# A change to a kernel

A Trainium2 kernel in raw Bass. Each change is traced through the code before it is run; then its result is given, and at the end why.

## The inputs

From the reference program:

~~~python
kernel_name = 'mk_hybrid_d1_jaxref_r8_f02bd1'
~~~

The reference program's inputs, by name, type and shape:

~~~text
L0_attn_a_x: float32 [16, 256, 128]
L0_attn_a_fwd_in_proj_w: float32 [512, 128]
L0_attn_a_fwd_conv_w: float32 [256, 4]
L0_attn_a_fwd_conv_b: float32 [256]
L0_attn_a_fwd_x_proj_w: float32 [40, 256]
L0_attn_a_fwd_dt_proj_w: float32 [256, 8]
L0_attn_a_fwd_dt_proj_b: float32 [256]
L0_attn_a_fwd_A_log: float32 [256, 16]
L0_attn_a_fwd_D: float32 [256]
L0_attn_a_fwd_out_proj_w: float32 [128, 256]
L0_attn_a_bwd_in_proj_w: float32 [512, 128]
L0_attn_a_bwd_conv_w: float32 [256, 4]
L0_attn_a_bwd_conv_b: float32 [256]
L0_attn_a_bwd_x_proj_w: float32 [40, 256]
L0_attn_a_bwd_dt_proj_w: float32 [256, 8]
L0_attn_a_bwd_dt_proj_b: float32 [256]
L0_attn_a_bwd_A_log: float32 [256, 16]
L0_attn_a_bwd_D: float32 [256]
L0_attn_a_bwd_out_proj_w: float32 [128, 256]
L0_attn_a_ln_gamma: float32 [128]
L0_attn_a_ln_beta: float32 [128]
L0_attn_b_ln1_g: float32 [128]
L0_attn_b_ln1_b: float32 [128]
L0_attn_b_ln2_g: float32 [128]
L0_attn_b_ln2_b: float32 [128]
L0_attn_b_att_time_mix: float32 [1, 1, 128]
L0_attn_b_att_combined_mix: float32 [1, 1, 128]
L0_attn_b_time_decay: float32 [128]
L0_attn_b_time_first: float32 [128]
L0_attn_b_Wk: float32 [128, 128]
L0_attn_b_Wv: float32 [128, 128]
L0_attn_b_Wr: float32 [128, 128]
L0_attn_b_Wo: float32 [128, 128]
L0_attn_b_ffn_time_mix: float32 [1, 1, 128]
L0_attn_b_ffn_combined_mix: float32 [1, 1, 128]
L0_attn_b_Fk: float32 [512, 128]
L0_attn_b_Fv: float32 [128, 512]
L0_attn_b_Fr: float32 [128, 128]
L0_ffn_gate_weight: float32 [8, 128]
L0_ffn_ln_gamma: float32 [128]
L0_ffn_ln_beta: float32 [128]
L0_ffn_wi: float32 [8, 128, 512]
L0_ffn_wo: float32 [8, 512, 128]
L0_ffn_conf_w1: float32 [64, 128]
L0_ffn_conf_b1: float32 [64]
L0_ffn_conf_w2: float32 [1, 64]
L0_ffn_conf_b2: float32 [1]
L0_ffn_comp_w: float32 [1, 128]
L0_ffn_comp_b: float32 [1]
~~~

## The kernel

This version passes the check below. Parts that the changes do not touch are left out, as marked.

~~~python
from contextlib import ExitStack
import concourse.bass as bass
from concourse import mybir
F32 = mybir.dt.float32
BF16 = mybir.dt.bfloat16
I32 = mybir.dt.int32
ALU = mybir.AluOpType
ACT = mybir.ActivationFunctionType
AX = mybir.AxisListType
P = 128
BATCH, T, D = 16, 256, 128
NTOK = BATCH * T
TILES = NTOK // P
GROUPS = 8
TG = TILES // GROUPS
QUARTERS = 4
TQ = TILES // QUARTERS
# ... lines 18 to 23 left out
CHUNKS = BATCH // CB
# ... lines 25 to 43 left out
EXPERTS, CAP, FF = 8, 256, 512
# ... lines 45 to 50 stand in the diff
        "D_f0", "D_f1", "D_b0", "D_b1", "ffn_g", "ffn_b", "ln1_g", "ln1_b", "ln2_g", "ln2_b",
        "att_tm", "att_cm", "ffn_tm", "ffn_cm", "decay", "first", "lo_mask", "hi_mask"]
# ... lines 53 to 60 stand in the diff
        sems = {}
        def sem(name):
            if name not in sems:
                sems[name] = ctx.enter_context(nc.semaphore(name))
# ... lines 65 to 71 stand in the diff
        wo = sb("wo", [P, EXPERTS, FT, D])
        w_misc = sb("w_misc", [P, 5120])
# ... lines 74 to 93 stand in the diff
        outproj = w_misc[:, 3488:4000].rearrange("p (r h n) -> p r h n", r=2, h=HALVES)
# ... lines 95 to 98 left out
        spare = [v[:].rearrange("p a b -> p (a b)") if len(v.shape) == 3 else v[:].rearrange("p a b c -> p (a b c)")
# ... lines 100 to 110 left out
        X = [PS[:, 0:2, :], PS[:, 2:4, :]]
        CB1 = PS[:, 4, :]
        G = PS[:, 5, :]
        Y = PS[:, 6:8, :]
        yo = tokn
        def flat(ap):
# ... lines 117 to 132 stand in the diff
        rS = work[:, 3 * NTOK:4 * NTOK]
        wsq = w_misc[:, 0:640].rearrange("p (w n) -> p w n", w=5)
# ... lines 135 to 141 stand in the diff
        out_dram = out.rearrange("b t d -> (b t) d").rearrange("(q t p) d -> q p t d", q=QUARTERS, p=P)
        SETUP = 15
# ... lines 144 to 166 stand in the diff
                                     scale=col("ffn_g"), bias=col("ffn_b")).then_inc(sem(f"e{f}_dT"), 1)
            for e in range(EXPERTS):
# ... lines 169 to 172 left out
                nc.scalar.activation(hT[:, e % 2].rearrange("p i c -> p (i c)"), flat(PS[:, b:b + 2, :]),
                                     ACT.Gelu).then_inc(sem(f"e{f}_gelu"), 1)
# ... lines 175 to 215 stand in the diff
                last.then_inc(sem(f"e{f}_o"), 1)
            pe.wait_ge(sem("wi_in"), 16)
            for e in range(EXPERTS):
                pe.wait_ge(sem(f"e{f}_dT"), e // 2 + 1)
                if e >= 2:
                    pe.wait_ge(sem(f"e{f}_gelu"), e - 1)
                for i in range(FT):
                    last = mm(PS[:, 4 + 2 * (e % 2) + i // 2, CAP * (i % 2):CAP * (i % 2) + CAP],
                              wi[:, e, P * i:P * i + P], dispT[:, CAP * e:CAP * e + CAP], start=True, stop=True)
                last.then_inc(sem(f"e{f}_h"), 1)
# ... lines 226 to 231 stand in the diff
                dve.wait_ge(sem(f"{name}_xm0"), g + 1)
                link(nc.vector.scalar_tensor_tensor(out=xg, in0=xT[:, 2 * g:2 * g + 2, PAD - 1:PAD - 1 + T],
                                                    scalar=prev_w, in1=xg, op0=ALU.mult, op1=ALU.add))
                nc.vector.scalar_tensor_tensor(out=xg, in0=xT[:, 2 * g:2 * g + 2, PAD + 1:PAD + 1 + T],
# ... lines 236 to 320 stand in the diff
                if g % 2 == 0:
                    pe.wait_ge(sem(ready), g // 2 + 1)
                if g >= 2:
                    pe.wait_ge(sem(f"{name}_out"), g - 1)
# ... lines 325 to 327 left out
        def act_turn(act, name, scale, bias):
            for g in range(GROUPS):
                act.wait_ge(sem(f"{name}_in"), g + 1)
                nc.scalar.activation(xT[:, 2 * g:2 * g + 2, PAD:PAD + T],
                                     PS[:, g % 2, :].rearrange("p (b t) -> p b t", b=2), ACT.Identity,
                                     scale=scale, bias=bias).then_inc(sem(f"{name}_out"), 1)
# ... lines 334 to 384 left out
                pe.wait_ge(sem("m_gfree"), number)
# ... lines 386 to 430 left out
        def act_bank(act, u, task):
# ... lines 432 to 442 left out
                    act.wait_ge(sem("m_gfree"), task_number(u, ("back", h, 1)) + 1)
                nc.scalar.activation(sz[:, v % 2, task[1], b], G, ACT.Copy).then_inc(sem("m_gfree"), 1)
            elif kind == "conv":
                nc.scalar.activation(xc[:, v % 2, task[1], b], G, ACT.Identity,
                                     bias=col(f"conv_b_{d}{task[1]}")).then_inc(sem("m_gfree"), 1)
# ... lines 448 to 450 left out
                nc.scalar.activation(raw[:, b], G[0:BC + RANK], ACT.Copy).then_inc(sem("m_gfree"), 1)
            elif kind == "dt":
                h = task[1]
                bias = col(f"dt_b_{d}{h}")
                if v >= 1 and q == 0:
                    act.wait_ge(sem("m_ysum"), STEPS * (v - 1) + STATE * h + 1)
                nc.scalar.activation(aux[h][:, b], G, ACT.Abs, bias=bias)
# ... lines 458 to 465 stand in the diff
            nc.scalar.activation(t2, t2, ACT.Silu).then_inc(sem(done), 1)
# ... lines 467 to 485 left out
            act.wait_ge(sem("m_gfree"), task_number(v - 1 + h, ("dt", h, 1)) + 1)
# ... lines 487 to 490 left out
        def dve_bank(dve, u, task):
            number = task_number(u, task)
            kind, q = task[0], task[-1]
            if kind == "back":
# ... lines 495 to 498 left out
                nc.vector.tensor_tensor(yg[:, h, block512(q)], G, sz[:, w % 2, h, block512(q)], ALU.mult).then_inc(
                    sem("m_gfree"), 1)
# ... lines 501 to 508 stand in the diff
            pool.wait_ge(sem("m_dt"), 2 * v + h + 1)
            if v >= 2:
                pool.wait_ge(sem("m_g"), task_number(v - 1, ("back", h, 1)) + 1)
            nc.gpsimd.tensor_tensor(du[:, v % 2, h], dt[:, v % 2, h], xc[:, v % 2, h], ALU.mult).then_inc(
# ... lines 513 to 515 left out
                dve.wait_ge(sem("m_gfree"), task_number(v - 1, ("xp", 1)) + 1)
# ... lines 517 to 529 left out
        def _(sp):
# ... lines 531 to 533 left out
            for dst, src in (
# ... lines 535 to 537 left out
                (xproj[:, 0], xproj_in[:, 0]), (xproj[:, 1], xproj_in[:, 1]),
# ... lines 539 to 547 stand in the diff
                sp.dma_start(x[:, TQ * q:TQ * q + TQ, :], x_dram[q]).then_inc(sem(f"x_back{q}"), 16)
            sp.wait_ge(sem("m_ysum"), STEPS * UNITS)
            for q in (2, 3):
                sp.dma_start(x[:, TQ * q:TQ * q + TQ, :], x_dram[q]).then_inc(sem(f"x_back{q}"), 16)
# ... lines 552 to 558 left out
            for q in range(QUARTERS):
                sp.wait_ge(sem("e1_x"), q + 1)
                sp.dma_start(out_dram[q], x[:, TQ * q:TQ * q + TQ, :]).then_inc(sem("stored"), 16)
# ... lines 562 to 577 stand in the diff
                    s = STEPS * u + k
# ... lines 579 to 588 left out
                    if k in (8, 16) and u == UNITS - 1:
# ... lines 590 to 610 stand in the diff
                        pool.wait_ge(sem("b_sig"), 1)
# ... lines 612 to 625 stand in the diff
            flat_a = acols[:].rearrange("p r h n -> p (r h n)")
            nc.scalar.activation(flat_a, flat_a, ACT.Exp).then_inc(sem("a_exp"), 1)
# ... lines 628 to 672 left out
                        act_dx(act, u + 1, 0)
# ... lines 674 to 683 stand in the diff
            nc.scalar.activation(small[:, 3:4], small[:, 2:3], ACT.Exp, scale=-1.0)
            nc.scalar.activation(small[:, 4:5], col("first"), ACT.Exp).then_inc(sem("b_ed"), 1)
            for g in range(GROUPS):
                act.wait_ge(sem("t3_out"), g + 1)
                nc.scalar.activation(xm[:, 512 * g:512 * g + 512].rearrange("p (b t) -> p b t", b=2),
                                     xT[:, 2 * g:2 * g + 2, PAD:PAD + T], ACT.Copy,
                                     scale=col("att_tm")).then_inc(sem("b_xm0"), 1)
            for g in range(GROUPS):
# ... lines 692 to 695 left out
                nc.scalar.activation(kS[:, sl], kS[:, sl], ACT.Exp).then_inc(sem("b_exp"), 1)
            act.wait_ge(sem("b_rcopy"), GROUPS)
            nc.scalar.activation(rS, rS, ACT.Sigmoid).then_inc(sem("b_sig"), 1)
            for g in range(GROUPS):
# ... lines 700 to 706 stand in the diff
                nc.scalar.activation(xm[:, 512 * g:512 * g + 512].rearrange("p (b t) -> p b t", b=2),
                                     xT[:, 2 * g:2 * g + 2, PAD:PAD + T], ACT.Copy,
                                     scale=col("ffn_tm")).then_inc(sem("c_xm0"), 1)
# ... lines 710 to 722 left out
        def _(pe):
# ... lines 724 to 765 left out
            for g in range(GROUPS):
                pe.wait_ge(sem("b_sy"), g + 1)
                if g >= 2:
                    pe.wait_ge(sem("b_x2"), g - 1)
                for i in range(TG):
                    t0 = PAD + P * (i % 2)
                    dst = PS[:, g % 2, D * i:D * i + D]
                    mm(dst, xT[:, 2 * g + i // 2, t0:t0 + P], ident[:], start=True, stop=False)
                    last = mm(dst, kvS[:, 512 * g + P * i:512 * g + P * i + P], wsq[:, 3, :], start=False, stop=True)
                last.then_inc(sem("b_att"), 1)
            pe_turn(pe, "t4", tokn, "n4_out")
            for g in range(GROUPS):
                pe.wait_ge(sem("c_xm"), g + 1)
                if g == 0:
                    pe.wait_ge(sem("t4_out"), GROUPS)
                    pe.wait_ge(sem("b_rcopy"), GROUPS)
# ... lines 782 to 804 left out
        def _(dve):
            chain = [0]
            def link(ins):
# ... lines 808 to 820 stand in the diff
                last = nc.vector.tensor_tensor(convw[:, rev], convw[:, rev], w1, ALU.mult)
            last.then_inc(sem("m_weights"), 1)
            dve.wait_ge(sem("n0_out"), QUARTERS)
# ... lines 824 to 831 left out
            for u in range(UNITS):
# ... lines 833 to 839 left out
                for k in range(STEPS):
# ... lines 841 to 856 left out
                    nc.vector.tensor_tensor_scan(hs[:, s % 3, way], dA[s % 3][:, way], xk[:, way], 0.0,
                                                 ALU.mult, ALU.add).then_inc(sem("m_scan"), 1)
# ... lines 859 to 883 stand in the diff
                link(nc.vector.scalar_tensor_tensor(out=mix[:, 2 * i:2 * i + 1], in0=col(cm), scalar=col("lo_mask"),
# ... lines 885 to 890 left out
            for g in range(GROUPS):
# ... lines 892 to 896 left out
                nc.vector.tensor_tensor(kvS[:, sl], PS[:, 2 + g % 2, :], kS[:, sl], ALU.mult).then_inc(
# ... lines 898 to 904 stand in the diff
                nc.vector.tensor_tensor_scan(a3[:, sl], ed, kvS[:, sl], 0.0, ALU.mult, ALU.add)
# ... lines 906 to 915 left out
            for g in range(GROUPS):
# ... lines 917 to 924 stand in the diff
                nc.vector.tensor_tensor(k2[:, g % 2, 2:4], k2[:, g % 2, 2:4], k2[:, g % 2, 2:4],
                                        ALU.mult).then_inc(sem("b_sqv"), 1)
                dve.wait_ge(sem("b_gate"), g + 1)
                xg = x[:, TG * g:TG * g + TG, :].rearrange("p t d -> p (t d)")
                link(nc.vector.tensor_tensor(sg[:, g % 2, :], sg[:, g % 2, :], PS[:, 4, :], ALU.mult))
# ... lines 930 to 936 stand in the diff
# ... lines 937 to 955 left out
# ... lines 956 to 962 stand in the diff
# ... lines 963 to 969 left out
        "outproj_in": np.stack([w[A + d + "out_proj_w"].T.reshape(HALVES, P, D).transpose(1, 0, 2) for d in dirs],
                               axis=1),
# ... lines 972 to 989 left out
~~~

## The check

Each version is built for the chip and then run in the instruction-level simulator with its race detector on. The run must end, and the outputs must be finite and agree with the reference within bounds. A version can fail by a data race, a semaphore race, a deadlock, NaN or inf, wrong values, a read of memory that it has not written, or a refusal by the build. The simulator fills memory that was never written with NaN and refuses most reads of bytes that still belong to an earlier tile.

## Change 1, to the kernel above

~~~diff
--- before.py
+++ after.py
@@ -45,6 +45,8 @@
 FT = FF // P
 SLOTS = EXPERTS * CAP
 STILES = SLOTS // P
+SE = CAP // P
+ROW = D + 2
 CLAMP = 60.0
 EPS = 1e-5
 COLS = ["conv_b_f0", "conv_b_f1", "conv_b_b0", "conv_b_b1", "dt_b_f0", "dt_b_f1", "dt_b_b0", "dt_b_b1",
@@ -53,8 +55,8 @@
 COL = {n: i for i, n in enumerate(COLS)}
 def layer(nc, x_in, cols_in, alog_in, rows_in, conv_in, inproj_in, xproj_in, dtproj_in, outproj_in, wsq_in,
           fk_in, fv_in, gate_in, wi_in, wo_in, ident_in, sel_in, tri_in, route_in, out):
-    dispatched = nc.dram_tensor("dispatched", (SLOTS + NTOK, D), F32, kind="Internal").ap()
-    expert_rows = nc.dram_tensor("expert_rows", (SLOTS, D), F32, kind="Internal").ap()
+    dispatched = [nc.dram_tensor(f"dispatched{f}", (SLOTS + NTOK, ROW), F32, kind="Internal").ap() for f in range(2)]
+    combined = [nc.dram_tensor(f"combined{f}", (SLOTS + NTOK, D), F32, kind="Internal").ap() for f in range(2)]
     with ExitStack() as ctx:
         def sb(name, shape, dt=F32):
             return ctx.enter_context(nc.sbuf_tensor(name, shape, dt))
@@ -65,7 +67,8 @@
             return sems[name]
         x = sb("x", [P, TILES, D])
         r = sb("r", [P, TILES, D])
-        tokn = sb("tokn", [P, TILES, D])
+        rows_out = sb("rows_out", [P, TILES, ROW])
+        tokn = rows_out[:, :, 0:D]
         xT = sb("xT", [P, BATCH, TP])
         work = sb("work", [P, 4 * NTOK])
         wi = sb("wi", [P, EXPERTS, FF])
@@ -74,20 +77,23 @@
         sel = sb("sel", [96, 2 * STATE, P], BF16)
         ident = sb("ident", [P, P])
         tri = sb("tri", [P, 2, P], BF16)
-        route = sb("route", [P, EXPERTS + 1 + TILES])
+        route = sb("route", [P, EXPERTS + 2 * TILES + STILES])
         cols = sb("cols", [P, len(COLS)])
         rows = sb("rows", [P, 2, D])
         acols = sb("acols", [P, 2, HALVES, STATE])
         gateT = sb("gateT", [P, EXPERTS])
-        small = sb("small", [P, 16])
+        small = sb("small", [P, 9])
         stats = sb("stats", [P, TILES, 6])
         mv = sb("mv", [P, TILES, 2])
-        sd = sb("sd", [P, TILES])
-        rstd = sb("rstd", [P, TILES])
+        var = sb("var", [P, 2, TILES])
+        rstd = sb("rstd", [P, 2, TILES])
+        shift = sb("shift", [P, 2, TILES])
+        minus_half = sb("minus_half", [P, 2, TQ])
         PS = ctx.enter_context(nc.psum_tensor("PS", [P, 8, 512], F32))
-        ecol, negone = small[:, 0:1], small[:, 1:2]
         def col(name):
             return cols[:, COL[name]:COL[name] + 1]
+        def tiles_of(q):
+            return slice(TQ * q, TQ * q + TQ)
         inproj = w_misc[:, 0:1024].rearrange("p (r n) -> p r n", r=2)
         convw = w_misc[:, 1024:3072].rearrange("p (r k n) -> p r k n", r=2, k=TAPS)
         xproj = w_misc[:, 3072:3488].rearrange("p (r h n) -> p r h n", r=2, h=HALVES)
@@ -117,16 +123,15 @@
             return ap.rearrange("p a n -> p (a n)")
         eo = work[:, 0:2048].rearrange("p (s d) -> p s d", s=STILES)
         dispT = work[:, 2048:4096]
-        rowsin = work[:, 4096:6144].rearrange("p (s d) -> p s d", s=STILES)
-        hT = work[:, 6144:8192].rearrange("p (b i c) -> p b i c", b=2, i=FT)
-        tokT = work[:, 8192:9216].rearrange("p (b t) -> p b t", b=2)
-        rt = [work[:, 9216 + 256 * i:9472 + 256 * i].rearrange("p (t e) -> p t e", e=EXPERTS) for i in range(8)]
-        rs = [work[:, 11264 + 32 * i:11296 + 32 * i] for i in range(12)]
+        hT = work[:, 4096:6144].rearrange("p (b i c) -> p b i c", b=2, i=FT)
+        tokT = work[:, 6144:7168].rearrange("p (b t) -> p b t", b=2)
+        slot_rows = work[:, 7168:7168 + STILES * ROW].rearrange("p (s d) -> p s d", s=STILES)
+        rt = [work[:, 9728 + 64 * i:9792 + 64 * i].rearrange("p (t e) -> p t e", e=EXPERTS) for i in range(8)]
+        rs = [work[:, 11264 + 8 * i:11272 + 8 * i] for i in range(12)]
+        got = r
         onehot = sb("onehot", [P, TILES, EXPERTS], BF16)
         put_at = sb("put_at", [P, TILES], I32)
-        get_at = sb("get_at", [P, TILES], I32)
-        weight = sb("weight", [P, TILES])
-        ones = sb("ones", [P, TILES])
+        back_at = sb("back_at", [P, STILES], I32)
         xm = work[:, 0:NTOK]
         kS = work[:, NTOK:2 * NTOK]
         kvS = work[:, 2 * NTOK:3 * NTOK]
@@ -135,7 +140,6 @@
         fk = w_misc[:, 640:1152]
         fv = w_misc[:, 1152:1664].rearrange("p (i n) -> p i n", i=FT)
         edT = w_misc[:, 1664:1664 + CT].rearrange("p (b t) -> p b t", b=CB)
-        a_s, b_s = r, tokn
         k2 = work[:, NTOK:2 * NTOK].rearrange("p (b i t) -> p b i t", b=2, i=FT)
         sg = work[:, 2 * NTOK:2 * NTOK + 1024].rearrange("p (b t) -> p b t", b=2)
         x_dram = x_in.rearrange("(q t p) d -> q p t d", q=QUARTERS, p=P)
@@ -144,23 +148,35 @@
         block = ctx.enter_context(nc.Block())
         def sp_experts(sp, f):
             sp.wait_ge(sem(f"e{f}_put"), 16 * TILES)
-            sp.dma_start(rowsin, dispatched[0:SLOTS, :].rearrange("(s p) d -> p s d", p=P)).then_inc(
-                sem(f"e{f}_rows"), 16)
-            for e in range(EXPERTS):
-                sp.wait_ge(sem(f"e{f}_eo"), e + 1)
-                sp.dma_start(expert_rows[CAP * e:CAP * e + CAP, :].rearrange("(s p) d -> p s d", p=P),
-                             eo[:, 2 * e:2 * e + 2, :]).then_inc(sem(f"e{f}_stored"), 16)
+            for g in range(4):
+                n = EXPERTS // 4
+                src = dispatched[f][CAP * n * g:CAP * n * (g + 1), :].rearrange("(e p i) d -> p e i d", e=n, i=SE)
+                sp.dma_start(slot_rows[:, SE * n * g:SE * n * (g + 1), :].rearrange("p (e i) d -> p e i d", e=n),
+                             src).then_inc(sem(f"e{f}_rows{g}"), 16)
+            sp.wait_ge(sem(f"e{f}_back"), 16 * STILES)
+            src = combined[f][SLOTS:SLOTS + NTOK, :].rearrange("(t p) d -> p t d", p=P)
+            for q in range(QUARTERS):
+                sp.dma_start(got[:, tiles_of(q), :], src[:, tiles_of(q), :]).then_inc(sem(f"e{f}_got{q}"), 16)
         def act_experts(act, f):
-            act_norm(act, f"e{f}a")
-            act_norm(act, f"e{f}b")
-            for g in range(GROUPS):
-                act.wait_ge(sem(f"e{f}_turned"), g + 1)
-                if g >= 2:
-                    act.wait_ge(sem(f"e{f}_logit"), g - 1)
-                nc.scalar.activation(tokT[:, g % 2, :], PS[:, g % 2, :], ACT.Identity, scale=col("ffn_g"),
-                                     bias=col("ffn_b")).then_inc(sem(f"e{f}_tokT"), 1)
-            act.wait_ge(sem(f"e{f}_sub"), 1)
-            nc.scalar.activation(rt[1], rt[0], ACT.Exp).then_inc(sem(f"e{f}_prob"), 1)
+            for i in range(QUARTERS + 2):
+                if f == 0 and i < QUARTERS:
+                    act.wait_ge(sem("n1_shift"), i + 1)
+                    for j in range(TQ * i, TQ * i + TQ):
+                        last = nc.scalar.activation(yo[:, j, :], yo[:, j, :], ACT.Identity,
+                                                    scale=rstd[:, 0, j:j + 1], bias=shift[:, 0, j:j + 1])
+                    last.then_inc(sem("n1_unit"), 1)
+                if 0 <= i - 1 < QUARTERS:
+                    for g in (2 * i - 2, 2 * i - 1):
+                        act.wait_ge(sem(f"e{f}_turned"), g + 1)
+                        if g >= 2:
+                            act.wait_ge(sem(f"e{f}_logit"), g - 1)
+                        nc.scalar.activation(tokT[:, g % 2, :], PS[:, g % 2, :], ACT.Identity, scale=col("ffn_g"),
+                                             bias=col("ffn_b")).then_inc(sem(f"e{f}_tokT"), 1)
+                if 0 <= i - 2:
+                    act.wait_ge(sem(f"e{f}_sub"), i - 1)
+                    if i >= 4:
+                        act.wait_ge(sem(f"e{f}_den"), i - 3)
+                    nc.scalar.activation(rt[2 + i % 2], rt[i % 2], ACT.Exp).then_inc(sem(f"e{f}_prob"), 1)
             for g in range(STILES // TG):
                 act.wait_ge(sem(f"e{f}_din"), g + 1)
                 nc.scalar.activation(dispT[:, 512 * g:512 * g + 512], PS[:, g % 2, :], ACT.Identity,
@@ -175,41 +191,49 @@
         def pe_experts(pe, f):
             mm = nc.tensor.matmul
             L = PS[:, 2, 0:TILES * EXPERTS].rearrange("p (t e) -> p t e", e=EXPERTS)
-            def logits(g):
-                pe.wait_ge(sem(f"e{f}_tokT"), g + 1)
-                for i in range(TG):
-                    last = mm(L[:, TG * g + i, :], tokT[:, g % 2, P * i:P * i + P], gateT[:], start=True, stop=True)
-                last.then_inc(sem(f"e{f}_logit"), 1)
-            for g in range(GROUPS):
-                if g % 2 == 0:
-                    pe.wait_ge(sem(f"e{f}b_out"), g // 2 + 1)
-                if g >= 2:
-                    pe.wait_ge(sem(f"e{f}_tokT"), g - 1)
-                for i in range(TG):
-                    last = nc.tensor.transpose(PS[:, g % 2, D * i:D * i + D], tokn[:, TG * g + i, :], ident[:])
-                last.then_inc(sem(f"e{f}_turned"), 1)
-                if g >= 1:
-                    logits(g - 1)
-            logits(GROUPS - 1)
-            pe.wait_ge(sem(f"e{f}_onehot"), 1)
-            oh = onehot[:].rearrange("p t e -> p (t e)")
-            mm(PS[:, 3, 0:256], tri[:, 0, :], oh, start=True, stop=True)
-            mm(PS[:, 3, 256:512], tri[:, 1, :], oh, start=True, stop=True).then_inc(sem(f"e{f}_counts"), 1)
-            pe.wait_ge(sem(f"e{f}_rows"), 16)
+            earlier = PS[:, 3, 0:TILES * EXPERTS].rearrange("p (t e) -> p t e", e=EXPERTS)
+            def counts(q):
+                pe.wait_ge(sem(f"e{f}_onehot"), q + 1)
+                mm(earlier[:, tiles_of(q), :], tri[:, 0, :], onehot[:, tiles_of(q), :], start=True, stop=False)
+                for j in range(TQ * q + TQ - 1):
+                    to = slice(max(j + 1, TQ * q), TQ * q + TQ)
+                    last = mm(earlier[:, to, :], tri[:, 1, :],
+                              onehot[:, j:j + 1, :].broadcast_to([P, to.stop - to.start, EXPERTS]), start=False,
+                              stop=(j == TQ * q + TQ - 2))
+                last.then_inc(sem(f"e{f}_counts"), 1)
+            for q in range(QUARTERS + 1):
+                if q < QUARTERS:
+                    pe.wait_ge(sem(f"e{f}_out"), q + 1)
+                    for g in (2 * q, 2 * q + 1):
+                        if g >= 2:
+                            pe.wait_ge(sem(f"e{f}_tokT"), g - 1)
+                        for i in range(TG):
+                            last = nc.tensor.transpose(PS[:, g % 2, D * i:D * i + D], tokn[:, TG * g + i, :],
+                                                       ident[:])
+                        last.then_inc(sem(f"e{f}_turned"), 1)
+                    for g in (2 * q, 2 * q + 1):
+                        pe.wait_ge(sem(f"e{f}_tokT"), g + 1)
+                        for i in range(TG):
+                            last = mm(L[:, TG * g + i, :], tokT[:, g % 2, P * i:P * i + P], gateT[:], start=True,
+                                      stop=True)
+                        last.then_inc(sem(f"e{f}_logit"), 1)
+                if q >= 1:
+                    counts(q - 1)
             for g in range(STILES // TG):
+                pe.wait_ge(sem(f"e{f}_rows{g}"), 16)
                 if g >= 2:
                     pe.wait_ge(sem(f"e{f}_dT"), g - 1)
                 for i in range(TG):
-                    last = nc.tensor.transpose(PS[:, g % 2, D * i:D * i + D], rowsin[:, TG * g + i, :], ident[:])
+                    last = nc.tensor.transpose(PS[:, g % 2, D * i:D * i + D], slot_rows[:, TG * g + i, 0:D], ident[:])
                 last.then_inc(sem(f"e{f}_din"), 1)
             def second(e):
                 pe.wait_ge(sem(f"e{f}_gelu"), e + 1)
                 if e == 0:
                     pe.wait_ge(sem("wo_in"), 16)
-                    pe.wait_ge(sem(f"e{f}_index"), 1)
+                    pe.wait_ge(sem(f"e{f}_index"), QUARTERS)
                 if e >= 2:
                     pe.wait_ge(sem(f"e{f}_eo"), e - 1)
-                for s in range(2):
+                for s in range(SE):
                     for i in range(FT):
                         last = mm(PS[:, 2 + e % 2, D * s:D * s + D], hT[:, e % 2, i, P * s:P * s + P],
                                   wo[:, e, i, :], start=(i == 0), stop=(i == FT - 1))
@@ -226,6 +250,27 @@
                 if e >= 1:
                     second(e - 1)
             second(EXPERTS - 1)
+        def pool_experts(pool, f):
+            for i in range(QUARTERS + 3):
+                if f == 0 and i < QUARTERS:
+                    pool.wait_ge(sem("n1_unit"), i + 1)
+                    nc.gpsimd.tensor_tensor(yo[:, tiles_of(i), :], yo[:, tiles_of(i), :],
+                                            rows[:, 0:1, :].broadcast_to([P, TQ, D]), ALU.mult).then_inc(
+                        sem("n1_gamma"), 1)
+                if i < QUARTERS:
+                    pool_rstd(pool, f"e{f}", i, slice(0, 2))
+                if 0 <= i - 3:
+                    pool.wait_ge(sem(f"e{f}_index"), i - 2)
+                    for j in range(TQ * (i - 3), TQ * (i - 2)):
+                        nc.gpsimd.indirect_dma_start(
+                            out=dispatched[f], out_offset=bass.IndirectOffsetOnAxis(ap=put_at[:, j:j + 1], axis=0),
+                            in_=rows_out[:, j, :], in_offset=None).then_inc(sem(f"e{f}_put"), 16)
+            for e in range(EXPERTS):
+                pool.wait_ge(sem(f"e{f}_eo"), e + 1)
+                for s in range(SE * e, SE * e + SE):
+                    nc.gpsimd.indirect_dma_start(
+                        out=combined[f], out_offset=bass.IndirectOffsetOnAxis(ap=back_at[:, s:s + 1], axis=0),
+                        in_=eo[:, s, :], in_offset=None).then_inc(sem(f"e{f}_back"), 16)
         def dve_mix(dve, link, name, prev_w, next_w):
             for g in range(GROUPS):
                 xg = xm[:, 512 * g:512 * g + 512].rearrange("p (b t) -> p b t", b=2)
@@ -236,85 +281,109 @@
                                                scalar=next_w, in1=xg, op0=ALU.mult, op1=ALU.add).then_inc(
                     sem(f"{name}_xm"), 1)
         def dve_experts(dve, link, f):
-            dve_norm_stats(dve, link, f"e{f}a", x)
-            dve_norm_apply(dve, link, f"e{f}a", x, r)
-            dve_norm_stats(dve, link, f"e{f}b", r)
-            dve_norm_apply(dve, link, f"e{f}b", r, tokn)
             L = PS[:, 2, 0:256].rearrange("p (t e) -> p t e", e=EXPERTS)
-            pre = PS[:, 3, 0:256].rearrange("p (t e) -> p t e", e=EXPERTS)
-            tot = PS[:, 3, 256:512].rearrange("p (t e) -> p t e", e=EXPERTS)
-            mx, mx2, rank, keep, slot, den = rs[0:6]
-            own = route[:, EXPERTS + 1:EXPERTS + 1 + TILES]
+            earlier = PS[:, 3, 0:256].rearrange("p (t e) -> p t e", e=EXPERTS)
+            mx, rank, keep, t1, t2, t3, t4, t5 = rs[2:10]
+            token = route[:, EXPERTS:EXPERTS + TILES]
+            own = route[:, EXPERTS + TILES:EXPERTS + 2 * TILES]
+            pri = route[:, 0:EXPERTS].rearrange("p (t e) -> p t e", t=1).broadcast_to([P, TQ, EXPERTS])
             def per_expert(v):
-                return v.rearrange("p (t e) -> p t e", e=1).broadcast_to([P, TILES, EXPERTS])
-            dve.wait_ge(sem(f"e{f}_logit"), GROUPS)
-            link(nc.vector.tensor_reduce(mx, L, AX.X, ALU.max))
-            nc.vector.tensor_tensor(rt[0], L, per_expert(mx), ALU.subtract).then_inc(sem(f"e{f}_sub"), 1)
-            dve.wait_ge(sem(f"e{f}_sub"), 1)
-            pri = route[:, 0:EXPERTS].rearrange("p (t e) -> p t e", t=1).broadcast_to([P, TILES, EXPERTS])
-            link(nc.vector.scalar_tensor_tensor(out=rt[2], in0=rt[0], scalar=0.0, in1=pri, op0=ALU.is_ge,
-                                                op1=ALU.mult))
-            link(nc.vector.tensor_reduce(mx2, rt[2], AX.X, ALU.max))
-            nc.vector.tensor_tensor(onehot[:], rt[2], per_expert(mx2), ALU.is_equal).then_inc(sem(f"e{f}_onehot"), 1)
-            dve.wait_ge(sem(f"e{f}_onehot"), 1)
-            dve.wait_ge(sem(f"e{f}_prob"), 1)
-            link(nc.vector.tensor_reduce(den, rt[1], AX.X, ALU.add))
-            nc.vector.reciprocal(weight[:], den)
-            dve.wait_ge(sem("ones"), 1)
-            dve.wait_ge(sem(f"e{f}_counts"), 1)
-            nc.vector.memset(rt[4][:, 0:1, :], 0.0)
-            link(nc.vector.tensor_copy(rt[3], tot))
-            for e in range(EXPERTS):
-                last = nc.vector.tensor_tensor_scan(rt[4][:, 1:TILES, e], ones[:, 1:TILES], rt[3][:, 0:TILES - 1, e],
-                                                    0.0, ALU.mult, ALU.add)
+                return v.rearrange("p (t e) -> p t e", e=1).broadcast_to([P, TQ, EXPERTS])
+            def choose(q):
+                qs = tiles_of(q)
+                sub, first = rt[q % 2], rs[q % 2]
+                dve.wait_ge(sem(f"e{f}_logit"), 2 * q + 2)
+                link(nc.vector.tensor_reduce(mx, L[:, qs, :], AX.X, ALU.max))
+                if q >= 2:
+                    dve.wait_ge(sem(f"e{f}_prob"), q - 1)
+                nc.vector.tensor_tensor(sub, L[:, qs, :], per_expert(mx), ALU.subtract).then_inc(sem(f"e{f}_sub"), 1)
+                dve.wait_ge(sem(f"e{f}_sub"), q + 1)
+                link(nc.vector.scalar_tensor_tensor(out=rt[4], in0=sub, scalar=0.0, in1=pri, op0=ALU.is_ge,
+                                                    op1=ALU.mult))
+                link(nc.vector.tensor_reduce(first, rt[4], AX.X, ALU.max))
+                nc.vector.tensor_tensor(onehot[:, qs, :], rt[4], per_expert(first), ALU.is_equal).then_inc(
+                    sem(f"e{f}_onehot"), 1)
+            def place(q):
+                qs = tiles_of(q)
+                first = rs[q % 2]
+                dve.wait_ge(sem(f"e{f}_onehot"), q + 1)
+                dve.wait_ge(sem(f"e{f}_counts"), q + 1)
+                link(nc.vector.tensor_tensor(rt[5], earlier[:, qs, :], onehot[:, qs, :], ALU.mult))
+                link(nc.vector.tensor_reduce(rank, rt[5], AX.X, ALU.add))
+                nc.vector.tensor_scalar(keep, rank, float(CAP), None, ALU.is_lt)
+                link(nc.vector.scalar_tensor_tensor(out=t1, in0=first, scalar=-float(CAP), in1=rank, op0=ALU.mult,
+                                                    op1=ALU.add))
+                link(nc.vector.tensor_tensor(t2, t1, token[:, qs], ALU.subtract))
+                link(nc.vector.tensor_tensor(t3, t2, keep, ALU.mult))
+                link(nc.vector.tensor_tensor(t4, t3, own[:, qs], ALU.add))
+                nc.vector.tensor_copy(put_at[:, qs], t4)
+                dve.wait_ge(sem(f"e{f}_prob"), q + 1)
+                nc.vector.tensor_reduce(t5, rt[2 + q % 2], AX.X, ALU.add).then_inc(sem(f"e{f}_den"), 1)
+                dve.wait_ge(sem(f"e{f}_den"), q + 1)
+                link(nc.vector.reciprocal(mx, t5))
+                nc.vector.tensor_tensor(rows_out[:, qs, D + 1], mx, keep, ALU.mult).then_inc(sem(f"e{f}_index"), 1)
+                dve.wait_ge(sem(f"e{f}_index"), q + 1)
+            for i in range(QUARTERS + 3):
+                if i < QUARTERS:
+                    if f == 0:
+                        dve.wait_ge(sem("n1_gamma"), i + 1)
+                        dve.wait_ge(sem("x_beta"), QUARTERS)
+                        link(nc.vector.tensor_tensor(x[:, tiles_of(i), :], x[:, tiles_of(i), :],
+                                                     yo[:, tiles_of(i), :], ALU.add))
+                    dve_stats(dve, link, f"e{f}", x, i)
+                if 0 <= i - 1 < QUARTERS:
+                    dve_apply(dve, f"e{f}", x, tokn, i - 1, 1)
+                if 0 <= i - 2 < QUARTERS:
+                    choose(i - 2)
+                if 0 <= i - 3:
+                    place(i - 3)
+            link(nc.vector.tensor_scalar(shift[:, 1, :], rstd[:, 0, :], 1.0, None, ALU.add))
+            link(nc.vector.tensor_tensor(shift[:, 0, :], mv[:, :, 0], rstd[:, 0, :], ALU.mult))
+            for j in range(TILES):
+                last = nc.vector.tensor_scalar(x[:, j, :], x[:, j, :], shift[:, 1, j:j + 1], shift[:, 0, j:j + 1],
+                                               ALU.mult, ALU.subtract)
             link(last)
-            link(nc.vector.tensor_tensor(rt[5], rt[4], pre, ALU.add))
-            link(nc.vector.tensor_tensor(rt[6], rt[5], onehot[:], ALU.mult))
-            link(nc.vector.tensor_reduce(rank, rt[6], AX.X, ALU.add))
-            link(nc.vector.tensor_scalar(keep, rank, float(CAP), None, ALU.is_lt))
-            nc.vector.tensor_tensor(weight[:], weight[:], keep, ALU.mult)
-            nc.vector.tensor_scalar(slot, mx2, -float(CAP), float(SLOTS), ALU.mult, ALU.add)
-            link(nc.vector.tensor_tensor(rs[6], rank, keep, ALU.mult))
-            link(nc.vector.tensor_tensor(slot, slot, rs[6], ALU.add))
-            nc.vector.tensor_copy(get_at[:], slot)
-            link(nc.vector.tensor_tensor(rs[7], slot, own, ALU.subtract))
-            link(nc.vector.tensor_tensor(rs[8], rs[7], keep, ALU.mult))
-            link(nc.vector.tensor_tensor(rs[9], rs[8], own, ALU.add))
-            nc.vector.tensor_copy(put_at[:], rs[9]).then_inc(sem(f"e{f}_index"), 1)
+            for g in range(4):
+                dve.wait_ge(sem(f"e{f}_rows{g}"), 16)
+            link(nc.vector.tensor_copy(back_at[:], slot_rows[:, :, D]))
             for e in range(EXPERTS):
                 dve.wait_ge(sem(f"e{f}_o"), e + 1)
-                nc.vector.tensor_copy(eo[:, 2 * e:2 * e + 2, :].rearrange("p s d -> p (s d)"),
-                                      PS[:, 2 + e % 2, 0:2 * D]).then_inc(sem(f"e{f}_eo"), 1)
-            link(nc.vector.tensor_tensor(x[:], x[:], r[:], ALU.add))
-            for q in range(QUARTERS):
-                dve.wait_ge(sem(f"e{f}_got{q}"), 16 * TQ)
-                for j in range(TQ * q, TQ * q + TQ):
-                    last = nc.vector.scalar_tensor_tensor(out=x[:, j, :], in0=tokn[:, j, :], scalar=weight[:, j:j + 1],
-                                                          in1=x[:, j, :], op0=ALU.mult, op1=ALU.add)
-                last.then_inc(sem(f"e{f}_x"), 1)
-        def dve_norm_stats(dve, link, name, src, ready=None):
-            for q in range(QUARTERS):
-                if ready:
-                    dve.wait_ge(sem(ready[0]), ready[1](q))
-                for j in range(TQ * q, TQ * q + TQ):
-                    last = nc.vector.bn_stats(stats[:, j, :], src[:, j, :])
-                link(last)
-                for j in range(TQ * q, TQ * q + TQ):
-                    last = nc.vector.bn_aggr(mv[:, j, :], stats[:, j, :])
-                last.then_inc(sem(f"{name}_var"), 1)
-        def act_norm(act, name):
-            for q in range(QUARTERS):
-                act.wait_ge(sem(f"{name}_var"), q + 1)
-                nc.scalar.activation(sd[:, TQ * q:TQ * q + TQ], mv[:, TQ * q:TQ * q + TQ, 1], ACT.Sqrt,
-                                     bias=ecol).then_inc(sem(f"{name}_sd"), 1)
-        def dve_norm_apply(dve, link, name, src, dst):
-            for q in range(QUARTERS):
-                dve.wait_ge(sem(f"{name}_sd"), q + 1)
-                link(nc.vector.reciprocal(rstd[:, TQ * q:TQ * q + TQ], sd[:, TQ * q:TQ * q + TQ]))
-                for j in range(TQ * q, TQ * q + TQ):
-                    last = nc.vector.tensor_scalar(dst[:, j, :], src[:, j, :], mv[:, j, 0:1], rstd[:, j:j + 1],
-                                                   ALU.subtract, ALU.mult)
-                last.then_inc(sem(f"{name}_out"), 1)
+                for i in range(SE):
+                    last = nc.vector.tensor_scalar(eo[:, SE * e + i, :], PS[:, 2 + e % 2, D * i:D * i + D],
+                                                   slot_rows[:, SE * e + i, D + 1:D + 2], None, ALU.mult)
+                last.then_inc(sem(f"e{f}_eo"), 1)
+        def dve_combine(dve, f, q):
+            dve.wait_ge(sem(f"e{f}_got{q}"), 16)
+            nc.vector.tensor_tensor(x[:, tiles_of(q), :], x[:, tiles_of(q), :], got[:, tiles_of(q), :],
+                                    ALU.add).then_inc(sem(f"e{f}_x"), 1)
+        def dve_stats(dve, link, name, src, q):
+            for j in range(TQ * q, TQ * q + TQ):
+                last = nc.vector.bn_stats(stats[:, j, :], src[:, j, :])
+            link(last)
+            for j in range(TQ * q, TQ * q + TQ):
+                last = nc.vector.bn_aggr(mv[:, j, :], stats[:, j, :])
+            link(last)
+            nc.vector.tensor_scalar(var[:, 0, tiles_of(q)], mv[:, tiles_of(q), 1], EPS, None, ALU.add)
+            nc.vector.tensor_scalar(var[:, 1, tiles_of(q)], mv[:, tiles_of(q), 1], 1.0 + EPS, EPS * EPS, ALU.mult,
+                                    ALU.add).then_inc(sem(f"{name}_var"), 1)
+        def pool_rstd(pool, name, q, which):
+            pool.wait_ge(sem(f"{name}_var"), q + 1)
+            nc.gpsimd.tensor_tensor(rstd[:, which, tiles_of(q)], var[:, which, tiles_of(q)], minus_half[:, which],
+                                    ALU.pow).then_inc(sem(f"{name}_rstd"), 1)
+        def dve_apply(dve, name, src, dst, q, which):
+            dve.wait_ge(sem(f"{name}_rstd"), q + 1)
+            for j in range(TQ * q, TQ * q + TQ):
+                last = nc.vector.tensor_scalar(dst[:, j, :], src[:, j, :], mv[:, j, 0:1],
+                                               rstd[:, which, j:j + 1], ALU.subtract, ALU.mult)
+            last.then_inc(sem(f"{name}_out"), 1)
+        def dve_norm(dve, link, name, src, dst, which, before=None):
+            for i in range(QUARTERS + 1):
+                if i < QUARTERS:
+                    if before:
+                        before(i)
+                    dve_stats(dve, link, name, src, i)
+                if i >= 1:
+                    dve_apply(dve, name, src, dst, i - 1, which)
             dve.wait_ge(sem(f"{name}_out"), QUARTERS)
         def pe_turn(pe, name, src, ready):
             for g in range(GROUPS):
@@ -458,8 +527,10 @@
                 nc.scalar.activation(dt[:, v % 2, h, b], G, ACT.Relu, bias=bias).then_inc(sem("m_gfree"), 1)
             else:
                 c = u - 1
-                nc.scalar.activation(yo[:, TQ * c + 4 * q:TQ * c + 4 * q + 4, :].rearrange("p t d -> p (t d)"), G,
-                                     ACT.Copy).then_inc(sem("m_gfree"), 1)
+                if u == 1 and q == 0:
+                    act.wait_ge(sem("slots_empty"), 16 * 6)
+                nc.scalar.activation(yo[:, TQ * c + 4 * q:TQ * c + 4 * q + 4, :],
+                                     G.rearrange("p (t d) -> p t d", d=D), ACT.Copy).then_inc(sem("m_gfree"), 1)
         def act_silu(act, v, t, done):
             act.wait_ge(sem("m_gfree"), task_number(v - 1, ("z", 1, 1)) + 1)
             t2 = t[:, v % 2].rearrange("p h t -> p (h t)")
@@ -501,8 +572,9 @@
             elif kind == "out" and u > CHUNKS:
                 c = u - 1 - CHUNKS
                 dve.wait_ge(sem("m_g"), number + 1)
-                yc = yo[:, TQ * c + 4 * q:TQ * c + 4 * q + 4, :].rearrange("p t d -> p (t d)")
-                nc.vector.tensor_tensor(yc, yc, G, ALU.add).then_inc(sem("m_gfree"), 1)
+                yc = yo[:, TQ * c + 4 * q:TQ * c + 4 * q + 4, :]
+                nc.vector.tensor_tensor(yc, yc, G.rearrange("p (t d) -> p t d", d=D), ALU.add).then_inc(
+                    sem("m_gfree"), 1)
         def pool_softplus(pool, v, h):
             pool.wait_ge(sem("m_sp"), 2 * v + h + 1)
             nc.gpsimd.tensor_tensor(dt[:, v % 2, h], dt[:, v % 2, h], aux[h], ALU.add).then_inc(sem("m_dt"), 1)
@@ -539,9 +611,14 @@
                 (outproj[:, 0], outproj_in[:, 0]), (outproj[:, 1], outproj_in[:, 1]), (dtproj, dtproj_in),
             ):
                 sp.dma_start(dst, src).then_inc(s, 16)
-            sp.wait_ge(sem("r_zero"), 1)
-            sp.dma_start(dispatched[0:SLOTS, :].rearrange("(s p) d -> p s d", p=P), r[:, 0:STILES, :]).then_inc(
-                sem("slots_zeroed"), 16)
+            sp.wait_ge(sem("slots_made"), 1)
+            for f in range(2):
+                sp.dma_start(dispatched[f][0:SLOTS, :].rearrange("(e p i) d -> p e i d", e=EXPERTS, i=SE),
+                             rows_out[:, 0:STILES, :].rearrange("p (e i) d -> p e i d", e=EXPERTS)).then_inc(
+                    sem("slots_empty"), 16)
+                for i in range(2):
+                    sp.dma_start(combined[f][SLOTS * (i + 1):SLOTS * (i + 2), :].rearrange("(s p) d -> p s d", p=P),
+                                 rows_out[:, 0:STILES, 0:D]).then_inc(sem("slots_empty"), 16)
             sp.wait_ge(sem("m_split"), UNITS)
             sp.wait_ge(sem("m_gfree"), task_number(UNITS - 1, ("dt", 1, 1)) + 1)
             for q in range(2):
@@ -562,16 +639,22 @@
             sp.wait_ge(sem("stored"), 16 * QUARTERS)
         @block.gpsimd
         def _(pool):
-            nc.gpsimd.memset(r[:, 0:STILES, :], 0.0).then_inc(sem("r_zero"), 1)
+            nc.gpsimd.memset(minus_half[:], -0.5).then_inc(sem("minus_half"), 1)
+            pool.wait_ge(sem("minus_half"), 1)
             nc.gpsimd.memset(xT[:, :, 0:PAD], 0.0)
             nc.gpsimd.memset(xT[:, :, PAD + T:TP], 0.0).then_inc(sem("pads_zero"), 1)
-            nc.gpsimd.memset(ones[:], 1.0).then_inc(sem("ones"), 1)
+            nc.gpsimd.memset(rows_out[:, 0:STILES, :], 0.0).then_inc(sem("rows_zero"), 1)
+            for q in range(QUARTERS):
+                pool_rstd(pool, "n0", q, 0)
             def add_beta(q):
                 pool.wait_ge(sem(f"x_back{q}"), 16)
                 xq = x[:, TQ * q:TQ * q + TQ, :]
                 nc.gpsimd.tensor_tensor(xq, xq, rows[:, 1:2, :].broadcast_to([P, TQ, D]), ALU.add).then_inc(
                     sem("x_beta"), 1)
             pool.wait_ge(sem("setup_in"), 16 * SETUP)
+            pool.wait_ge(sem("rows_zero"), 1)
+            nc.gpsimd.tensor_copy(rows_out[:, 0:STILES, D], route[:, EXPERTS + 2 * TILES:]).then_inc(
+                sem("slots_made"), 1)
             pool_softplus(pool, 0, 0)
             for u in range(UNITS):
                 for k in range(STEPS):
@@ -590,21 +673,17 @@
                         add_beta((k - 8) // 8)
             for q in (2, 3):
                 add_beta(q)
+            pool.wait_ge(sem("slots_empty"), 16 * 6)
+            nc.gpsimd.tensor_copy(rows_out[:, :, D], route[:, EXPERTS + TILES:EXPERTS + 2 * TILES]).then_inc(
+                sem("own_rows"), 1)
+            pool.wait_ge(sem("own_rows"), 1)
+            for q in range(QUARTERS):
+                pool_rstd(pool, "n1", q, 0)
             for f in range(2):
+                pool_experts(pool, f)
                 if f == 0:
-                    pool.wait_ge(sem("slots_zeroed"), 16)
-                pool.wait_ge(sem(f"e{f}_index"), 1)
-                for j in range(TILES):
-                    nc.gpsimd.indirect_dma_start(
-                        out=dispatched, out_offset=bass.IndirectOffsetOnAxis(ap=put_at[:, j:j + 1], axis=0),
-                        in_=tokn[:, j, :], in_offset=None).then_inc(sem(f"e{f}_put"), 16)
-                pool.wait_ge(sem(f"e{f}_stored"), 16 * EXPERTS)
-                pool.wait_ge(sem(f"e{f}_put"), 16 * TILES)
-                for j in range(TILES):
-                    nc.gpsimd.indirect_dma_start(
-                        out=tokn[:, j, :], out_offset=None, in_=expert_rows,
-                        in_offset=bass.IndirectOffsetOnAxis(ap=get_at[:, j:j + 1], axis=0)).then_inc(
-                        sem(f"e{f}_got{j // TQ}"), 16)
+                    for q in range(QUARTERS):
+                        pool_rstd(pool, "n3", q, 1)
                 if f == 0:
                     for g in range(GROUPS):
                         pool.wait_ge(sem("b_y"), g + 1)
@@ -612,14 +691,14 @@
                         sl = slice(512 * g, 512 * g + 512)
                         nc.gpsimd.tensor_tensor(kvS[:, sl], kvS[:, sl], rS[:, sl], ALU.mult).then_inc(
                             sem("b_sy"), 1)
+                    for q in range(QUARTERS):
+                        pool_rstd(pool, "n4", q, 0)
                     for g in range(GROUPS):
                         pool.wait_ge(sem("b_relu"), 2 * g + 2)
                         nc.gpsimd.tensor_tensor(k2[:, g % 2, 0:2], k2[:, g % 2, 0:2], k2[:, g % 2, 0:2],
                                                 ALU.mult).then_inc(sem("b_sqp"), 1)
         @block.scalar
         def _(act):
-            act.wait_ge(sem("eps"), 1)
-            act_norm(act, "n0")
             act.wait_ge(sem("setup_in"), 16 * SETUP)
             act.wait_ge(sem("pads_zero"), 1)
             act_turn(act, "t0", 1.0, 0.0)
@@ -674,10 +753,7 @@
             act_leave(act, UNITS - 1, 1)
             for task, _ in bank_tasks(UNITS):
                 act_bank(act, UNITS, task)
-            act_norm(act, "n1")
             act_experts(act, 0)
-            act_norm(act, "n2")
-            act_norm(act, "n3")
             act_turn(act, "t3", col("ln1_g"), col("ln1_b"))
             nc.scalar.activation(small[:, 2:3], col("decay"), ACT.Exp).then_inc(sem("b_ed"), 1)
             act.wait_ge(sem("b_ed"), 1)
@@ -700,7 +776,6 @@
                 act.wait_ge(sem("b_att"), g + 1)
                 nc.scalar.activation(r[:, TG * g:TG * g + TG, :].rearrange("p t d -> p (t d)"), PS[:, g % 2, :],
                                      ACT.Copy).then_inc(sem("b_x2"), 1)
-            act_norm(act, "n4")
             act_turn(act, "t4", col("ln2_g"), col("ln2_b"))
             for g in range(GROUPS):
                 act.wait_ge(sem("t4_out"), g + 1)
@@ -808,13 +883,8 @@
                 chain[0] += 1
                 ins.then_inc(sem("dve_chain"), 1)
                 dve.wait_ge(sem("dve_chain"), chain[0])
-            nc.vector.memset(ecol, EPS).then_inc(sem("eps"), 1)
             dA4 = [v.rearrange("p (b t) -> p b t", b=CB) for v in dA]
-            for q in range(QUARTERS):
-                dve.wait_ge(sem(f"x_in{q}"), 16)
-            dve.wait_ge(sem("slots_zeroed"), 16)
-            dve_norm_stats(dve, link, "n0", x)
-            dve_norm_apply(dve, link, "n0", x, r)
+            dve_norm(dve, link, "n0", x, r, 0, before=lambda q: dve.wait_ge(sem(f"x_in{q}"), 16))
             dve.wait_ge(sem("setup_in"), 16 * SETUP)
             for rev in range(2):
                 w1 = inproj[:, rev, 0:INNER].rearrange("p (k n) -> p k n", k=1).broadcast_to([P, TAPS, INNER])
@@ -859,25 +929,19 @@
             for task, _ in bank_tasks(UNITS):
                 dve_bank(dve, UNITS, task)
             dve.wait_ge(sem("m_gfree"), bank_count(UNITS + 1))
-            dve.wait_ge(sem("x_beta"), QUARTERS)
-            dve_norm_stats(dve, link, "n1", yo)
-            for q in range(QUARTERS):
-                dve.wait_ge(sem("n1_sd"), q + 1)
-                tiles = range(TQ * q, TQ * q + TQ)
-                nc.vector.reciprocal(rstd[:, TQ * q:TQ * q + TQ], sd[:, TQ * q:TQ * q + TQ])
-                for j in tiles:
-                    last = nc.vector.scalar_tensor_tensor(out=yo[:, j, :], in0=yo[:, j, :], scalar=mv[:, j, 0:1],
-                                                          in1=rows[:, 0, :], op0=ALU.subtract, op1=ALU.mult)
-                link(last)
-                for j in tiles:
-                    last = nc.vector.scalar_tensor_tensor(out=x[:, j, :], in0=yo[:, j, :], scalar=rstd[:, j:j + 1],
-                                                          in1=x[:, j, :], op0=ALU.mult, op1=ALU.add)
-            link(last)
+            for i in range(QUARTERS + 1):
+                if i < QUARTERS:
+                    dve_stats(dve, link, "n1", yo, i)
+                if i >= 1:
+                    dve.wait_ge(sem("n1_rstd"), i)
+                    nc.vector.scalar_tensor_tensor(out=shift[:, 0, tiles_of(i - 1)], in0=mv[:, tiles_of(i - 1), 0],
+                                                   scalar=-1.0, in1=rstd[:, 0, tiles_of(i - 1)], op0=ALU.mult,
+                                                   op1=ALU.mult).then_inc(sem("n1_shift"), 1)
             dve_experts(dve, link, 0)
-            dve_norm_stats(dve, link, "n2", x, ready=("e0_x", lambda q: q + 1))
-            dve_norm_apply(dve, link, "n2", x, r)
-            dve_norm_stats(dve, link, "n3", r)
-            dve_norm_apply(dve, link, "n3", r, tokn)
+            def combine(q):
+                dve_combine(dve, 0, q)
+                dve.wait_ge(sem("e0_x"), q + 1)
+            dve_norm(dve, link, "n3", x, tokn, 1, before=combine)
             mix = small[:, 5:9]
             for i, (tm, cm) in enumerate((("att_tm", "att_cm"), ("ffn_tm", "ffn_cm"))):
                 link(nc.vector.tensor_scalar(mix[:, 2 * i:2 * i + 1], col(tm), -1.0, 1.0, ALU.mult, ALU.add))
@@ -898,7 +962,8 @@
                     sem("b_kv"), 1)
             dve.wait_ge(sem("b_kv"), GROUPS)
             dve.wait_ge(sem("t3_in"), GROUPS)
-            a3, b3 = (v[:].rearrange("p t d -> p (t d)") for v in (a_s, b_s))
+            a3 = r[:].rearrange("p t d -> p (t d)")
+            b3 = rows_out[:].rearrange("p t d -> p (t d)")[:, 0:NTOK]
             ed = edT.rearrange("p b t -> p (b t)")
             for m in range(CHUNKS):
                 sl = slice(CT * m, CT * m + CT)
@@ -917,8 +982,7 @@
                 sl = slice(512 * g, 512 * g + 512)
                 link(nc.vector.reciprocal(kS[:, sl], kS[:, sl]))
                 nc.vector.tensor_tensor(kvS[:, sl], kvS[:, sl], kS[:, sl], ALU.mult).then_inc(sem("b_y"), 1)
-            dve_norm_stats(dve, link, "n4", r, ready=("b_x2", lambda q: 2 * q + 2))
-            dve_norm_apply(dve, link, "n4", r, tokn)
+            dve_norm(dve, link, "n4", r, tokn, 0, before=lambda q: dve.wait_ge(sem("b_x2"), 2 * q + 2))
             dve_mix(dve, link, "c", mix[:, 2:3], mix[:, 3:4])
             for g in range(GROUPS):
                 dve.wait_ge(sem("b_relu"), 2 * g + 2)
@@ -930,7 +994,10 @@
                 link(nc.vector.tensor_tensor(xg, xg, sg[:, g % 2, :], ALU.add))
                 nc.vector.tensor_tensor(xg, xg, PS[:, 6, :], ALU.add).then_inc(sem("b_x3"), 1)
             dve.wait_ge(sem("b_x3"), GROUPS)
+            nc.vector.tensor_copy(rows_out[:, :, D], route[:, EXPERTS + TILES:EXPERTS + 2 * TILES])
             dve_experts(dve, link, 1)
+            for q in range(QUARTERS):
+                dve_combine(dve, 1, q)
 def kernel(**inputs):
     import numpy as np
     import ml_dtypes
@@ -956,7 +1023,9 @@
     tri = np.ones((P, 2, P), ml_dtypes.bfloat16)
     tri[:, 0] = np.triu(np.ones((P, P)), 1)
     tok = np.arange(P)[:, None] + P * np.arange(TILES)[None]
-    route = np.concatenate([np.tile(np.arange(EXPERTS, 0, -1), (P, 1)), np.zeros((P, 1)), SLOTS + tok],
+    spare = (CAP * np.arange(EXPERTS)[None, :, None] + SE * np.arange(P)[:, None, None]
+             + np.arange(SE)[None, None]).reshape(P, STILES)
+    route = np.concatenate([np.tile(np.arange(EXPERTS, 0, -1), (P, 1)), tok, SLOTS + tok, spare],
                            axis=1).astype(np.float32)
     arrays = {
         "x_in": w[A + "x"].reshape(NTOK, D),
~~~

### Trace

**1. The hunks, in order.** Constants: TILES 32, TQ 8, TG 4, STILES 16, SE 2, ROW 130.
- `dispatched[f]` (6144×130) and `combined[f]` (6144×128), one pair per expert layer.
- `tokn` and `yo` become columns 0:128 of `rows_out`; column 128 is the return row, 129 the weight.
- `route` grows to 88 columns; new `var`, `shift`, `minus_half`; `rstd` grows to [P, 2, TILES].
- `work` is recut: `slot_rows` 7168:9248, `rt` per quarter, `got = r`, `back_at`.
- `sp_experts`: four loads `rows{g}`, four `got{q}` after `back`.
- `act_experts`, `pe_experts`, `pool_experts`, `dve_experts`: routing per quarter; logits in bank 2, counts in bank 3.
- Norms: `ALU.pow` on GpSimd replaces Sqrt and reciprocal; semaphores `_var`, `_rstd`, `_out`.
- ScalarE's first `yo` write waits for `slots_empty` 96.
- SP fills the DRAM slots with six DMAs.
- `act_norm` calls, the `eps` wait and the `slots_zeroed` waits go.
- `b3` aliases `rows_out`; column 128 is rewritten before layer 1.
- Host `route`: priority, `tok`, `SLOTS + tok`, `spare`.

**2. DRAM fill.** Pool memsets `rows_out[:, 0:16]`, waits `rows_zero`, copies `spare` into column 128 and raises `slots_made`. SP issues 2 × (1 + 2) = 6 DMAs, which matches `16 * 6`. `combined[f]` rows 2048:6144 are zeroed, exactly the rows that `got` reads. Two later writers of `rows_out`, ScalarE's `yo` copy and Pool's column copy, wait for 96. `r` is no longer a DMA source, so VectorE's removed `slots_zeroed` wait guarded nothing that remains.

**3. Index arithmetic.** `first` = 8 − e. For a kept token `t4` = (−256·first + rank − tok) + 2048 + tok = 256e + rank. A dropped token gets 2048 + tok, a row never loaded. `slot_rows[p, 2e+i]` holds row 256e + 2p + i, and `spare` names that same row for an empty slot, so all scatter indices into `combined` are unique and below 6144. Empty slots carry weight 0 and finite data.

**4. Norm arithmetic.** The second norm sees variance v/(v+ε), so the joint factor is (v(1+ε) + ε²)^−½, whose base is `var[:, 1]`. The residual x + (x−m)·rstd equals x·(1+rstd) − m·rstd, which `shift[:, 1]` and `shift[:, 0]` hold. Values agree.

**5. Operand legality.** The GpSimd operands `var`, `minus_half`, `rstd` and `yo` are all in SBUF. On `ALU.pow` for GpSimd and a zero-step moving operand in `counts`, the Trainium skill does not say; both stay open and carry no verdict. Each new VectorE instruction has at most one PSUM tensor input. SBUF growth is below 1 KiB per partition.

**6. Accumulation in `counts`.** For q = 0, `start=True` writes columns 0:64, then j = 0..6 add onto tiles j+1:8. For q = 3, j = 0..30 add within tiles 24:32. Each group finishes before the next `start=True`, and every addition lands on columns that its own first matmul wrote. The sums are right.

**7. Deadlock, f = 0.** VectorE trip i runs `dve_stats(i)`, `dve_apply(i-1)`, `choose(i-2)`, `place(i-3)`. Trip 3 needs `n1_gamma` 4, hence `n1_unit` 4, hence ScalarE trip 2 finished. That trip needs `turned` 4 (from `e0_out` 2) and `sub` 1, both raised in VectorE trip 2. `place(0)` needs `counts` 1, which needs `onehot` 1 and `tokT` 4, and `prob` 1; all come from trip 2. ScalarE trip 4 waits `sub` 3 and `den` 1, from VectorE trips 4 and 3. Pool waits `index` 1 only after `pool_rstd` for quarter 3. No cycle appears.

**8. SBUF reuse inside routing.** `rt[q % 2]` is rewritten after `prob` ≥ q−1. `rt[2 + i % 2]` is rewritten after `den` ≥ i−3. `tokT[g % 2]` is rewritten after `logit` ≥ g−1. `mv` of `n1` is overwritten only behind the chain `n1_shift` → `n1_unit` → `n1_gamma`, and `rstd[:, 0]` only behind that chain and `e0_var`. `got` is written after `back` 256 and read after `got{q}` 16. Each of these has its wait.

**9. Bank 2: is `logits(q)` ordered against `choose(q-1)`?** Writer: `mm(L[:, TG * g + i, :], ...)`, after `pe.wait_ge(tokT, g + 1)`. Reader: `tensor_reduce(mx, L[:, qs, :], ...)` and the subtract, after `dve.wait_ge(logit, 2 * q + 2)`.
- Take q = 1. VectorE trip 2 runs `dve_apply(1)`, raising `e0_out` to 2, and then `choose(0)`, which reads bank 2 columns 0:64.
- TensorE, released by `e0_out` 2, transposes g = 2 and 3, waits `tokT` 3 and writes columns 64:96.
- ScalarE raises `tokT` to 3 in its trip 2 after `turned` 3 and `logit` 1. Its wait on `sub` 1 comes later in that trip.
- TensorE's wait on `onehot` 1 sits in `counts(0)`, after these logits.
- For q = 3, ScalarE has waited only `sub` 2, which covers `choose(1)` but not `choose(2)`.

So nothing orders TensorE's write against VectorE's reads of the same bank on all 128 partitions. The Trainium skill, "PSUM — Partial Sum Buffer", states that two engines on one bank and quadrant collide even at disjoint columns, and that the guard goes by bank and not by address. The removed line `dve.wait_ge(sem(f"e{f}_logit"), GROUPS)` was that guard. This is an unordered pair in quarters 1 to 3 of both layers.

**10. Bank 3: `counts(q)` against `place(q-1)`.** `counts(1)` waits `onehot` 2, raised by `choose(1)` in VectorE trip 3. The next VectorE work is `place(0)`, which reads `earlier[:, 0:8]` in bank 3 after `counts` 1. TensorE writes columns 64:128 in nine... corrected count: one opening matmul plus j = 0..14, sixteen matmuls. It waits on neither `den` nor `index` there. TensorE is released by `onehot` 2, which VectorE raises right before it goes on to `place(0)`, so the overlap is likely in time as well. The same holds for `counts(3)` against `place(2)`.

**11. Later bank use.** `second(0)` waits `index` 4 before it writes bank 2, and `second(1)` follows it into bank 3, so those are guarded. `back_at` is written before the first `eo` increment that Pool waits for.

**12. Layer 1 and `b3`.** `b3` overwrites flat columns 0:4096 of `rows_out` after `t3_in` 8. `n4` and `e1` rewrite columns 0:128, the added copy restores column 128, and `place` rewrites column 129 before `index` releases the scatter. The mamba aliases of `work` and `r` lie in lines left out.

**13. Weighing.** Indices, values and wait counts hold. A build refusal of `ALU.pow` would come first, but no printed line shows one. The unordered bank 2 pair of step 9 is missing its order on every schedule and is met first, in layer 0 quarter 1; the bank 3 pair of step 10 follows. A pass would need the detector to judge these disjoint columns by address alone, since no line closes either pair. The forecast is a PSUM bank conflict reported as a data race.

Verdict before the run: it fails with a data race (chance of passing: 24 in 100).

### Result

The version failed with a data race.

~~~text
PsumBankConflict: PSUM bank conflict (core 0): PE WRITE(PS) and the earlier DVE READ(PS) both use PSUM bank 2, partitions 0-31, and nothing orders them: the earlier instruction is DVE instruction #856 and engine PE is only synchronized with DVE instructions through #854.
Prior Instruction I-12725 : DVE TensorTensor wait:S[dve_chain]>=26 out=[dt.float32@work_set+9728:[[16384, 128], [1, 64]]] in=[dt.float32@PS_set+1024:[[4096, 128], [1, 64]], dt.float32@work_set+11280:[[16384, 128], [1, 8], [0, 8]]] op=AluOpType.subtract  update:S[e0_sub]++1
Current Instruction I-9588 :  PE Matmult wait:S[e0_tokT]>=3 out=[dt.float32@PS_set+1088:[[4096, 128], [1, 8]]] in=[dt.float32@gateT_set:[[8, 128], [1, 8]], dt.float32@work_set+6144:[[16384, 128], [1, 128]]] start_tensor_calc=True stop_tensor_calc=True tile_size=(128, 128) tile_position=(0, 0) 
~~~

## Trying a fix

Step 9: DVE #856 is the `e0_sub` subtract reading bank 2; PE's matmul waits only `e0_tokT` 3 and knows DVE through #854. PE needs `sub` q before quarter q's logits, and, for step 10's bank 3 twin, `den` q before `counts(q)`.

~~~diff
--- before.py
+++ after.py
@@ -195,4 +195,6 @@
             def counts(q):
                 pe.wait_ge(sem(f"e{f}_onehot"), q + 1)
+                if q >= 1:
+                    pe.wait_ge(sem(f"e{f}_den"), q)
                 mm(earlier[:, tiles_of(q), :], tri[:, 0, :], onehot[:, tiles_of(q), :], start=True, stop=False)
                 for j in range(TQ * q + TQ - 1):
@@ -212,4 +214,6 @@
                                                        ident[:])
                         last.then_inc(sem(f"e{f}_turned"), 1)
+                    if q >= 1:
+                        pe.wait_ge(sem(f"e{f}_sub"), q)
                     for g in (2 * q, 2 * q + 1):
                         pe.wait_ge(sem(f"e{f}_tokT"), g + 1)
~~~

`sub` q follows both bank 2 reads of `choose(q-1)`; `den` q follows the linked bank 3 read of `place(q-1)`. The new risk is a cycle, but `choose(q-1)` needs logits of TensorE's trip q-1 and `place(q-1)` needs `counts(q-1)` of trip q, both earlier than the new waits. `prob` q needs only transposes of trip q. A later fault, hidden so far in the combine or layer 1, remains the larger doubt. Chance of passing: 77 in 100.

The patched version failed with a data race.

~~~text
PsumBankConflict: PSUM bank conflict (core 0): PE WRITE(PS) and the earlier Activation READ(PS) both use PSUM bank 0, partitions 0-31, and nothing orders them: the earlier instruction is Activation instruction #1108 and engine PE is only synchronized with Activation instructions through #1107. Two engines may not access one 2048-byte PSUM bank within the same 32-partition quadrant at the same time, reads included and whether or not their bytes overlap (here partitions 0-127 on Activation and 0-127 on PE): the bank is one single-ported RAM per partition and the hardware does not arbitrate. On trn2 the NEFF runs to completion and NRT reports TRAINIUM_NC_ERROR_TYPE_PSUM_COLLISION (NRT_EXEC_COMPLETED_WITH_ERR, code 1004), a colliding read can return corrupted data and a colliding Activation or DVE write is mostly dropped; measured for every pairing of a PE write, an Activation read or write and a DVE read or write in one block, clean across quadrants and across banks. Order the two with a semaphore wait, or put them on different banks. (neuron-cc's scheduler fences such pairs, in a pass 
~~~

### A second try, on top of the first

The first fault is gone; a second it hid shows. The message, cut before the instructions, sets PE's write to bank 0 against Activation read #1108, PE knowing Activation through #1107. That likely is `pe_turn(pe, "t4", tokn, "n4_out")`. In the `b_att` loop PE waits at most `b_x2` 6, yet group 6 uses bank 0 and its copy raises `b_x2` 7. Before the change every `n4` statistic, hence `b_x2` 8, preceded `n4_out` 1. The new line `dve_norm(dve, link, "n4", r, tokn, 0, ...)` applies quarter 0 after the statistics of quarter 1, so `n4_out` 1 implies only `b_x2` 4. PE needs `b_x2` 8 before this turn, which frees bank 1 too; a wait on PE keeps the quartered norm. At `t3`, TensorE has already waited `dT` 4.

~~~diff
--- before.py
+++ after.py
@@ -853,4 +853,5 @@
                     last = mm(dst, kvS[:, 512 * g + P * i:512 * g + P * i + P], wsq[:, 3, :], start=False, stop=True)
                 last.then_inc(sem("b_att"), 1)
+            pe.wait_ge(sem("b_x2"), GROUPS)
             pe_turn(pe, "t4", tokn, "n4_out")
             for g in range(GROUPS):
~~~

`b_x2` 8 follows ScalarE's copies of groups 6 and 7, the last reads of banks 0 and 1 before the turn. No cycle arises: those copies need only `b_att` 7 and 8, already issued by TensorE, and ScalarE reaches its own `t4` turn after them. The remaining doubt is an order that layer 1 or a left-out line inherited from the old norms; layer 1 starts behind `b_x3` 8, which limits it. Chance of passing: 84 in 100.

The patched version passed the check.

The run confirms the `b_x2` wait: the bank 0 report is gone and none follows. The bank 3 wait was not tested alone, and nothing ran on a chip. The patch cures, giving up overlap of logits, counts and the first `t4` transposes with the readers before them. By reading, not by a run, a VectorE wait for `b_x2` 8 before `n4`'s first `dve_apply` would also serve. That the `t4` turn writes banks 0 and 1 is inferred from the reads in `act_turn`: the lines of `pe_turn` that write them are left out. "`prob` q needs only transposes" is false: ScalarE also waits `sub` q. `choose(q-1)` raises it, so still no cycle follows.

## Why change 1 failed

The rule comes from the Trainium skill, "PSUM — Partial Sum Buffer": two engines on one bank and quadrant collide even at disjoint columns. A chip would be harmed too: when the accesses overlap it raises an error and the reader can get wrong data. The whole-layer `logit` wait protected the logits. The second fault adds a rule: `n4_out` was raised per quarter before as well, but its first increment now comes before the pass of statistics is finished, so it no longer carries the order that the whole pass gave to banks 0 and 1.

The trace in hindsight. Step 9 decided the first fault: it named the bank, the quarter and both accesses of the first message. Step 10's pair was never run to a report, but it holds by reading; the patched version orders it.

No step followed the banks from the attention loop into the `t4` turn. Step 12 treats `n4` as a rewriter of `rows_out` columns, and step 11 stops at the expert matmuls, so the trace missed the second fault. Step 13's claim that the wait counts hold is too wide: `n4_out` 1 no longer stood for `b_x2` 8.

Step 5's open doubts are settled for the build, since the failing version was built with both forms, and the patched version keeps both and passes. On a chip they are not run. Step 12 rested on left-out lines for the aliases of `work` and `r`.

To carry over. When a change pipelines a PSUM result in parts that share one bank, check that each TensorE write of a later part is ordered, directly or through other semaphores, after the other engines' earlier accesses to that bank and quadrant. Disjoint columns do not separate two engines; another bank or another quadrant does. When a whole pass becomes parts, check also what its first increment used to imply for other banks.
